# A change to a kernel

A Trainium2 kernel in Tile for eight cores. Each change is traced through the code before it is run; then its result is given, and at the end why.

## The inputs

From the reference program:

~~~python
kernel_name = 'mk_prb_d1_jaxref_r8_7908f4'
~~~

The reference program's inputs, by name, type and shape, before any split over the cores:

~~~text
L0_attn_x: bfloat16 [16, 512, 128]
L0_attn_Wqkv: bfloat16 [384, 128]
L0_attn_Wout: bfloat16 [128, 128]
L0_ffn_Wq: bfloat16 [128, 128]
L0_ffn_Wk_c: bfloat16 [128, 32]
L0_ffn_Wv_c: bfloat16 [128, 32]
L0_ffn_Wk: bfloat16 [32, 128]
L0_ffn_Wv: bfloat16 [32, 128]
L0_ffn_Wo: bfloat16 [128, 128]
L0_ffn_W_shared_in: bfloat16 [128, 512]
L0_ffn_W_shared_out: bfloat16 [256, 128]
L0_ffn_W1_shared: bfloat16 [128, 512]
L0_ffn_W2_experts: bfloat16 [8, 256, 128]
L0_ffn_Wg_gate: bfloat16 [128, 2]
L0_ffn_We_gate: bfloat16 [128, 8]
L0_ffn_group_bias: bfloat16 [2]
L0_ffn_expert_bias: bfloat16 [8]
L0_ffn_norm1_w: bfloat16 [128]
L0_ffn_norm2_w: bfloat16 [128]
~~~

## The kernel

This version passes the check below.

~~~python
import numpy as np
from concourse import mybir
from concourse.libnrt import PhysicalAddress, get_dma_mask_from_physical, logical_to_physical_core_id
from concourse.masks import make_identity
ACT = mybir.ActivationFunctionType
ALU = mybir.AluOpType
AX = mybir.AxisListType
BF = mybir.dt.bfloat16
F32 = mybir.dt.float32
EPS = 1e-6
SCALE = float(1.0 / np.sqrt(8.0))
SAFE = 70.0
EXP_FLOOR = float(np.exp(-50.0))
AV_LAG = 300
def input_shard_spec():
    return {"L0_attn_x": (("core_a", "core_b", "hbm"), None, None)}
def _tables():
    inv = 1.0 / 10000.0 ** (np.arange(0, 8, 2, dtype=np.float32) / 8)
    ang = np.arange(512, dtype=np.float32)[:, None] * inv[None, :]
    d = (np.arange(128) % 8) // 2
    a = ang[:, d].T.reshape(128, 128, 4).transpose(0, 2, 1).reshape(128, 512)
    rope = np.stack([np.cos(a), np.sin(a)], 1).astype(np.float32)
    cf = np.zeros((128, 64), np.float32)
    ones = np.zeros((128, 4, 32), np.float32)
    blk = np.zeros((128, 16), np.float32)
    for i in range(8):
        cf[(np.arange(128) % 64) // 8 == i, i] = 1
    cf[8::16, 21] = EPS
    for i in range(4):
        ones[:, i, 8 * i:8 * i + 8] = 1
        for j in range(4):
            cf[:, 32 + 4 * i + j] = j < i
            cf[:, 48 + 4 * i + j] = j > i
    blk[np.arange(128), np.arange(128) // 8] = 1
    sel = np.zeros((128, 2, 128), np.float32)
    for j in range(4):
        for th in range(2):
            for tt in range(2):
                for d in range(8):
                    sel[8 * (4 * j + 2 * th + tt) + d, th, 32 * j + 16 * tt + d] = 1
    return rope, cf, np.concatenate([ones.reshape(128, 128), blk, sel.reshape(128, 256)], 1)
def kernel(tc, ins, outs):
    nc = tc.nc
    V, S, T, G = nc.vector, nc.scalar, nc.tensor, nc.gpsimd
    x_d = ins["L0_attn_x"]
    import ml_dtypes
    rope_np, cf_np, cb_np = _tables()
    rope_d = nc.inline_tensor(rope_np.reshape(128, 1024), name="rope_c")
    f32_d = nc.inline_tensor(cf_np, name="f32_c")
    pad = np.zeros((128, 2, 2048), ml_dtypes.bfloat16)
    for h in range(2):
        pad[32 * h + 8::64, h] = 1
    pad_d = nc.inline_tensor(pad.reshape(128, 4096), name="pad_c")
    bf_d = nc.inline_tensor(cb_np.astype(ml_dtypes.bfloat16), name="bf_c")
    with tc.sbuf_pool(name="cst", bufs=1) as cst, tc.sbuf_pool(name="wk", bufs=2) as wk, \
            tc.sbuf_pool(name="kp", bufs=1) as kp, \
            tc.sbuf_pool(name="ep", bufs=10) as ep, \
            tc.psum_pool(name="ps_e", bufs=2) as ps_e, tc.psum_pool(name="ps_a", bufs=1) as ps_a, \
            tc.psum_pool(name="ps_w", bufs=2) as ps_w, tc.psum_pool(name="ps_f", bufs=1) as ps_f:
        def ftile(dt=F32):
            t = ps_f.tile([128, 2048 // (2 if dt == BF else 4)], dt, name="fps", tag="f")
            return t
        def wtile(dt=F32, n=512, name="w"):
            t = ps_w.tile([128, 2048 // (2 if dt == BF else 4)], dt, name="wps", tag="w")
            return t
        x_sb = cst.tile([128, 2, 4, 128], BF, name="x_sb")
        nc.sync.dma_start(out=x_sb[:, 0], in_=x_d[0].rearrange("(p a) d -> p a d", a=4))
        nc.sync.dma_start(out=x_sb[:, 1], in_=x_d[1].rearrange("(p a) d -> p a d", a=4))
        wkvc = cst.tile([128, 64], BF, name="wkvc")
        nc.scalar.dma_start(out=wkvc[:, 0:32], in_=ins["L0_ffn_Wk_c"][:, :])
        nc.sync.dma_start(out=wkvc[:, 32:64], in_=ins["L0_ffn_Wv_c"][:, :])
        wkv = cst.tile([64, 2, 128], BF, name="wkv")
        G.memset(wkv[:], 0.0)
        ident = cst.tile([128, 128], BF, name="ident")
        make_identity(nc, ident[:])
        mhalf = cst.tile([128, 4], F32, name="mhalf")
        G.memset(mhalf[:], -0.5)
        identf = cst.tile([128, 128], F32, name="identf")
        make_identity(nc, identf[:])
        one_r = cst.tile([1, 128], BF, name="one_r")
        G.memset(one_r[:], 1.0)
        nc.scalar.dma_start(out=wkv[0:32, 0, :], in_=ins["L0_ffn_Wk"][:, :])
        nc.sync.dma_start(out=wkv[32:64, 1, :], in_=ins["L0_ffn_Wv"][:, :])
        gate = []
        def fetch(out, src, eng=nc.sync):
            d = eng.dma_start(out=out, in_=src)
            if gate:
                tc.add_manual_dep(d.ins, gate[0].ins.name,
                                  mybir.DependencyInfo(mybir.DependencyClass.NoSync, mybir.DependencyReason.DATA), reason="later")
        def load(name, shape, src, eng=nc.sync):
            t = cst.tile(shape, BF, name=name)
            fetch(t[:], src, eng)
            return t
        w2 = cst.tile([128, 7, 128], BF, name="w2")
        nc.scalar.dma_start(out=w2[:, 0, :], in_=ins["L0_ffn_Wq"][:, :])
        wqkv = load("wqkv", [128, 3, 128], ins["L0_attn_Wqkv"].rearrange("(a p) d -> p a d", p=128))
        wout = load("wout", [128, 128], ins["L0_attn_Wout"][:, :])
        rope = cst.tile([128, 2, 512], F32, name="rope")
        nc.sync.dma_start(out=rope[:].rearrange("p a t -> p (a t)"), in_=rope_d[:, :])
        cf = cst.tile([128, 64], F32, name="cf")
        nc.sync.dma_start(out=cf[:], in_=f32_d[:, :])
        cb = load("cb", [128, 400], bf_d[:, :])
        ones_i = cb[:, 0:128].rearrange("p (i k) -> p i k", i=4)
        blk = cb[:, 128:144]
        sel = cb[:, 144:400].rearrange("p (h k) -> p h k", h=2)
        vpad = []
        for k in range(4):
            vp = cst.tile([128, 4, 4, 2, 96], BF, name=f"vpad{k}")
            vpad.append(vp)
        q4s = [cst.tile([128, 4, 512], BF, name=f"q4{b}") for b in range(2)]
        k4s = [None, None]
        def zero(t, pat):
            G.memset(t[:].rearrange(pat).bitcast(mybir.dt.uint32), 0)
        def clear(vp):
            zero(vp, "p a b c d -> p (a b c d)")
            G.memset(vp[:].rearrange("p a j h (t c) -> p (a j h) t c", c=48)[:, :, :, 8:9], 1.0)
        xnf = cst.tile([128, 2, 4, 128], F32, name="xnf")
        xn = cst.tile([128, 2, 2, 4, 128], BF, name="xn")
        xnT = cst.tile([128, 2, 2, 512], BF, name="xnT")
        def rsqrt_small(out, in_, add):
            t = wk.tile([128, 4], F32, name="rs_t")
            V.tensor_scalar(t[:], in_, scalar1=add, scalar2=None, op0=ALU.add)
            G.tensor_tensor(out, t[:], mhalf[:], op=ALU.pow)
        norms = {}
        def statistics(b):
            st = wk.tile([128, 4, 6], F32, name="st")
            ag = wk.tile([128, 4, 2], F32, name="ag")
            for a in range(4):
                V.bn_stats(st[:, a, :], x_sb[:, b, a, :])
            for a in range(4):
                V.bn_aggr(ag[:, a, :], st[:, a, :])
            rs = wk.tile([128, 4], F32, name="rs")
            rsqrt_small(rs[:], ag[:, :, 1], 1e-5)
            norms[b] = ag, rs
        def layer_norm(b):
            ag, rs = norms[b]
            for a in range(4):
                (G if b else V).tensor_scalar(xnf[:, b, a, :], x_sb[:, b, a, :], scalar1=ag[:, a, 0:1], scalar2=rs[:, a:a + 1],
                                              op0=ALU.subtract, op1=ALU.mult)
            (G if b else V).tensor_copy(xn[:, b, 0], xnf[:, b])
            (G if b else V).tensor_tensor(xn[:, b, 1], xnf[:, b], xn[:, b, 0], op=ALU.subtract)
            for h in range(2):
                tp = wtile(BF)
                for a in range(4):
                    norms["mm", b, h] = T.transpose(tp[:, 128 * a:128 * a + 128], xn[:, b, h, a, :], ident[:])
                (V.tensor_copy if h == 0 or b else S.copy)(xnT[:, b, h, :], tp[:, 0:512])
        def weights2():
            wkvcT = cst.tile([64, 128], BF, name="wkvcT")
            tp = wtile(BF)
            T.transpose(tp[0:64, 0:128], wkvc[:], ident[:])
            V.tensor_copy(wkvcT[:], tp[0:64, 0:128])
            pw = wtile()
            T.matmul(pw[:, 0:256], lhsT=wkvcT[:], rhs=wkv[:].rearrange("p a b -> p (a b)"), start=True, stop=True)
            S.copy(w2[:, 2, :], pw[:, 0:128])
            S.copy(w2[:, 6, :], pw[:, 128:256])
            V.tensor_tensor(w2[:, 4, :], pw[:, 0:128], w2[:, 2, :], op=ALU.subtract)
            for s in (0, 2, 4):
                src = w2[:, s, :].rearrange("p (h t) -> p h t", t=2)
                dst = w2[:, s + 1, :].rearrange("p (h t) -> p h t", t=2)
                S.mul(dst[:, :, 0:1], src[:, :, 1:2], -1.0)
                S.copy(dst[:, :, 1:2], src[:, :, 0:1])
        wT = cst.tile([128, 4, 128], BF, name="wT")
        def weights1():
            tp = ftile(BF)
            for a in range(4):
                mm = T.transpose(tp[:, 128 * a:128 * a + 128], wqkv[:, a, :] if a < 3 else wout[:], ident[:])
                tc.add_manual_dep(mm.ins, norms["mm", 0, 0].ins.name,
                                  mybir.DependencyInfo(mybir.DependencyClass.NoSync, mybir.DependencyReason.DATA), reason="order")
            S.copy(wT[:].rearrange("p a b -> p (a b)"), tp[:, 0:512])
        wpad = cst.tile([128, 2, 2, 128], BF, name="wpad")
        def weights_out():
            p = wtile()
            for n, w in ((0, wo[:]), (1, wT[:, 3, :])):
                for th in range(2):
                    T.matmul(p[:, 256 * n + 128 * th:256 * n + 128 * th + 128], lhsT=sel[:, th, :], rhs=w, start=True, stop=True)
            V.tensor_copy(wpad[:].rearrange("p n h d -> p (n h d)"), p[:])
        nb = cst.tile([128, 2, 128], F32, name="nb")
        def weights_ffn():
            pn = ftile()
            T.matmul(pn[:, 0:256], lhsT=one_r[:], rhs=n12[:].rearrange("p a b -> p (a b)"), start=True, stop=True)
            V.tensor_copy(nb[:].rearrange("p a b -> p (a b)"), pn[:, 0:256])
        def queries_keys(at, b, copy=V.tensor_copy, tile=wtile):
            hi, lo = xnT[:, b, 0, :], xnT[:, b, 1, :]
            qT = cst.tile([128, 512], BF, name=f"qT{at}{b}")
            kT = cst.tile([128, 512], BF, name=f"kT{at}{b}")
            for which, dst in ((0, qT), (1, kT)):
                if at == 0:
                    p = tile()
                    T.matmul(p[:], lhsT=wT[:, which, :], rhs=hi, start=True, stop=True)
                    copy(dst[:], p[:])
                else:
                    tt = []
                    for r in range(2):
                        p = wtile()
                        mm = [(2 * which + r, hi), (2 * which + r, lo)] + ([(4 + r, hi)] if which else [])
                        for n, (wi, xx) in enumerate(mm):
                            T.matmul(p[:], lhsT=w2[:, wi, :], rhs=xx, start=(n == 0), stop=(n == len(mm) - 1))
                        t = wk.tile([128, 512], F32, name=f"rope{r}", tag=("th", "u")[r])
                        V.tensor_tensor(t[:], p[:], rope[:, r, :], op=ALU.mult)
                        tt.append(t)
                    (G if b else V).tensor_tensor(dst[:], tt[0][:], tt[1][:], op=ALU.add)
            return qT, kT
        def head_values(at, b):
            vp = vpad[2 * at + b]
            p = wtile()
            for kc in range(4):
                T.matmul(p[:, 128 * kc:128 * kc + 128], lhsT=xnT[:, b, 0, 128 * kc:128 * kc + 128],
                         rhs=(wT[:, 2, :] if at == 0 else w2[:, 6, :]), start=True, stop=True)
            copy = S.copy if b == 0 else V.tensor_copy
            dst = vp[:].rearrange("p a j h (t c) -> p (a j h) t c", c=48)
            copy(dst[:, :, :, 0:8], p[:].rearrange("p (a t d) -> p a t d", t=2, d=8))
            return vp
        def masked(b, kT):
            km = kp.tile([128, 8, 512], BF, name=f"km{b}", tag=f"kk{2 * b}")
            for i in (0, 4, 1, 5, 2, 6, 3, 7):
                (G if b else V).tensor_scalar(km[:, i, :], kT[:], scalar1=cf[:, i:i + 1], scalar2=None, op0=ALU.mult)
            return km
        def spread(b, qT, kT, name, slot):
            for src, n in ((qT, "q"), (kT, "k")):
                bounce = tc.dram_tile([128, 512], BF, name=f"{n}d{name}{b}")
                nc.sync.dma_start(out=bounce[:, :], in_=src[:])
                for g in range(4):
                    dst = q4s[slot] if n == "q" else k4s[slot][g % 2]
                    d = nc.sync.dma_start(out=dst[32 * g:32 * g + 8, :, :],
                                          in_=bounce[32 * g:32 * g + 32, :].rearrange("(t d) f -> d t f", t=4))
            return d
        def rowmax(b, name, ts, slot, more=False, last=False):
            q4, k4 = q4s[slot], k4s[slot]
            for t in ts:
                mp = wk.tile([128, 16], BF, name="mp")
                for qc in range(4):
                    for n, g in enumerate((0, 2, 1, 3)):
                        p = ftile() if more and (4 * qc + n) % 3 == 2 else wtile()
                        r = slice(64 * (g // 2), 64 * (g // 2) + 64)
                        T.matmul(p[:], lhsT=q4[r, t, 128 * qc:128 * qc + 128], rhs=k4[g % 2][r, t, :], start=True, stop=True)
                        V.tensor_reduce(mp[:, 4 * g + qc:4 * g + qc + 1], p[:], op=ALU.max, axis=AX.X, negate=True)
                tp = wtile(BF)
                if last:
                    for qc in range(4):
                        T.transpose(tp[0:4, 128 * qc:128 * qc + 128], mp[:, qc:16:4], ident[:])
                    mT = wk.tile([4, 512], BF, name="mT4")
                    with tc.high_priority():
                        S.copy(mT[:], tp[0:4, 0:512])
                    nc.sync.dma_start(out=q4[8:128:32, t, :], in_=mT[:])
                    continue
                T.transpose(tp[0:16, 0:128], mp[:], ident[:])
                mT = wk.tile([16, 128], BF, name="mT")
                V.tensor_copy(mT[:], tp[0:16, 0:128])
                bounce = tc.dram_tile([16, 128], BF, name=f"md{name}{b}{t}")
                nc.sync.dma_start(out=bounce[:, :], in_=mT[:])
                nc.sync.dma_start(out=q4[8:128:32, t, :], in_=bounce[:, :].rearrange("(g c) f -> g (c f)", g=4))
        def attend(at, b, vp, plain=None, clip=False, slot=0, before=None, final=False, tile=None):
            num = {}
            def scores(t, kc):
                es = []
                for h in range(2):
                    p = ps_e.tile([128, 2, 512], F32, name="pe")
                    for gg in range(2):
                        cs = slice(128 * kc, 128 * kc + 128)
                        r = slice(64 * gg, 64 * gg + 64)
                        if plain is not None:
                            l, rr = plain[1][r, 4 * h + t, cs], plain[0][r, :]
                        else:
                            l, rr = k4s[slot][h][r, t, cs], q4s[slot][r, t, :]
                        T.matmul(p[:, gg, :], lhsT=l, rhs=rr, start=True, stop=True)
                    e = ep.tile([128, 2, 512], BF, name="e")
                    last = S.activation(e[:].rearrange("p a b -> p (a b)"), p[:].rearrange("p a b -> p (a b)"), ACT.Exp, scale=SCALE)
                    if clip:
                        on_pool = h == 0 and kc % 2 == 0 and not (final and t == 3)
                        last = (G if on_pool else V).tensor_scalar(e[:], e[:], scalar1=EXP_FLOOR, scalar2=None, op0=ALU.max)
                    es.append(e)
                return t, kc, es, last
            def values(t, kc, es, last):
                th, tt = t // 2, t % 2
                if th not in num:
                    n = tile() if tile else ps_a.tile([128, 512], F32, name="num")
                    num[th] = n
                todo = [(num[th], lambda j: vp[:, kc, j, th, 32 * tt:32 * tt + 32], tt == 0 and kc == 0, tt == 1 and kc == 3)]
                for dst, lhs, start, stop in todo:
                    first = None
                    for j in range(4):
                        with tc.high_priority(offset=None if first else -AV_LAG):
                            mm = T.matmul(dst[32 * j:32 * j + 32, :], lhsT=lhs(j), rhs=es[j % 2][:, j // 2, :], start=start, stop=stop)
                        kind = mybir.DependencyClass.NoSync if first else mybir.DependencyClass.Sync
                        tc.add_manual_dep(mm.ins, (first or last).ins.name, mybir.DependencyInfo(kind, mybir.DependencyReason.DATA),
                                          reason="the four heads' products side by side")
                        first = first or mm
            def normalize(th):
                fast = b != at and th == 1
                nS = wk.tile([128, 512], F32, name="nS")
                with tc.high_priority():
                    if at == 0:
                        S.activation(nS[:], num[th][:], ACT.Identity, bias=cf[:, 21:22])
                    else:
                        S.copy(nS[:], num[th][:])
                if fast:
                    def later():
                        rp = wtile()
                        for a in range(4):
                            T.transpose(rp[:, 128 * a:128 * a + 128], nS[:, 128 * a:128 * a + 128], identf[:])
                        rv = rp[:].rearrange("p (a h d) -> p a h d", a=4, h=8)
                        rc = wk.tile([128, 4, 8], F32, name="rc")
                        V.reciprocal(rc[:], rv[:, :, :, 8])
                        oN = wk.tile([128, 4, 8, 16], BF, name="oN")
                        V.tensor_tensor(oN[:], rv, rc[:].unsqueeze(3).to_broadcast([128, 4, 8, 16]), op=ALU.mult)
                        tp = ftile(BF)
                        for a in range(4):
                            T.transpose(tp[:, 128 * a:128 * a + 128], oN[:, a].rearrange("p h d -> p (h d)"), ident[:])
                        oT = cst.tile([128, 512], BF, name=f"oT{at}{b}{th}")
                        V.tensor_copy(oT[:], tp[:, 0:512])
                        return oT, wpad[:, 1 - at, th, :]
                    return later
                d1 = tc.dram_tile([8, 512], F32, name=f"d1{at}{b}{th}")
                d2 = tc.dram_tile([8, 512], F32, name=f"d2{at}{b}{th}")
                dC = wk.tile([128, 32], F32, name="dC")
                rS = wk.tile([128, 512], F32, name="rS", tag="rS")
                nc.sync.dma_start(out=d1[:, :], in_=nS[8:128:16, :])
                nc.sync.dma_start(out=dC[:], in_=d1[:].rearrange("h (s c) -> (h s) c", s=16))
                V.reciprocal(dC[:], dC[:])
                nc.sync.dma_start(out=d2[:].rearrange("h (s c) -> (h s) c", s=16), in_=dC[:])
                nc.sync.dma_start(out=rS[:], in_=d2[:].unsqueeze(1).to_broadcast([8, 16, 512]))
                oT = cst.tile([128, 512], BF, name=f"oT{at}{b}{th}")
                G.tensor_tensor(oT[:], nS[:], rS[:], op=ALU.mult)
                return oT, wpad[:, 1 - at, th, :]
            out = []
            def flush(held):
                values(*held)
                if held[0] % 2 == 1 and held[1] == 3:
                    out.append(normalize(held[0] // 2))
            held = []
            for t in range(4):
                while final and t == 3 and held:
                    flush(held.pop(0))
                yield
                if before:
                    before(t)
                for kc in range(4):
                    held.append(scores(t, kc))
                    if len(held) > (2 if clip else 1):
                        flush(held.pop(0))
            while held:
                flush(held.pop(0))
            return out
        def ready(parts):
            return [x() if callable(x) else x for x in parts]
        def run(gen):
            while True:
                try:
                    next(gen)
                except StopIteration as e:
                    return e.value
        def project(p, parts):
            for a in range(4):
                for n, (oT, w) in enumerate(parts):
                    T.matmul(p[:, 128 * a:128 * a + 128], lhsT=oT[:, 128 * a:128 * a + 128], rhs=w, start=(n == 0), stop=(n == len(parts) - 1))
        def rms_stat(y):
            ms = wk.tile([128, 4], F32, name="ms")
            junk = wk.tile([128, 128], F32, name="junk")
            for a in range(4):
                V.scalar_tensor_tensor(junk[:], y[:, a, :], 1.0 / 128.0, y[:, a, :], op0=ALU.mult, op1=ALU.mult, accum_out=ms[:, a:a + 1])
            rs = wk.tile([128, 4], F32, name="rs2")
            rsqrt_small(rs[:], ms[:], EPS)
            return rs
        def ffn(b, oT, res, early=True):
            p = ftile()
            project(p, oT)
            y = wk.tile([128, 4, 128], F32, name="y", tag="y")
            V.tensor_tensor(y[:], p[:].rearrange("p (a d) -> p a d", a=4), xnf[:, b], op=ALU.add)
            rs = rms_stat(y)
            x2f = wk.tile([128, 4, 128], F32, name="x2f")
            x2 = wk.tile([128, 4, 128], BF, name="x2")
            x2l = wk.tile([128, 4, 128], BF, name="x2l")
            for a in range(4):
                V.scalar_tensor_tensor(x2f[:, a, :], y[:, a, :], rs[:, a:a + 1], nb[:, 0, :], op0=ALU.mult, op1=ALU.mult)
            V.tensor_copy(x2[:], x2f[:])
            G.tensor_tensor(x2l[:], x2f[:], x2[:], op=ALU.subtract)
            x2T = wk.tile([128, 2, 512], BF, name="x2T")
            tp = ftile(BF)
            for n, xx in enumerate((x2, x2l)):
                for a in range(4):
                    T.transpose(tp[:, 512 * n + 128 * a:512 * n + 128 * a + 128], xx[:, a, :], ident[:])
                with tc.high_priority():
                    S.copy(x2T[:, n], tp[:, 512 * n:512 * n + 512])
            x2T, x2lT = x2T[:, 0], x2T[:, 1]
            pg = ftile()
            for a in range(4):
                o = pg[:, 16 * a:16 * a + 10]
                T.matmul(o, lhsT=x2T[:, 128 * a:128 * a + 128], rhs=wg[:], start=True, stop=False)
                T.matmul(o, lhsT=x2lT[:, 128 * a:128 * a + 128], rhs=wg[:], start=False, stop=False)
                T.matmul(o, lhsT=one_r[:], rhs=gb[:], start=False, stop=True)
            L = wk.tile([128, 4, 16], F32, name="L")
            V.tensor_copy(L[:, :, 0:10], pg[:, 0:64].rearrange("p (a e) -> p a e", a=4)[:, :, 0:10])
            def sm(n, name):
                return wk.tile([128, 4, n], F32, name=name)
            d, s0, nd, eg, Eg, mx, ex, den = sm(1, "gd"), sm(1, "gs0"), sm(1, "gnd"), sm(1, "geg"), sm(4, "gE"), sm(1, "gmx"), sm(4, "gex"), sm(1, "gden")
            V.tensor_tensor(d[:], L[:, :, 8:9], L[:, :, 9:10], op=ALU.subtract)
            V.tensor_scalar(s0[:], d[:], scalar1=0.0, scalar2=None, op0=ALU.is_ge)
            V.scalar_tensor_tensor(nd[:], d[:], -1.0, d[:], op0=ALU.mult, op1=ALU.min)
            with tc.high_priority():
                S.activation(eg[:], nd[:], ACT.Exp)
            V.tensor_tensor(Eg[:], L[:, :, 0:4], L[:, :, 4:8], op=ALU.subtract)
            V.tensor_tensor(Eg[:], Eg[:], s0[:].to_broadcast([128, 4, 4]), op=ALU.mult)
            V.tensor_tensor(Eg[:], Eg[:], L[:, :, 4:8], op=ALU.add)
            V.tensor_reduce(mx[:], Eg[:], op=ALU.max, axis=AX.X)
            V.tensor_tensor(Eg[:], Eg[:], mx[:].to_broadcast([128, 4, 4]), op=ALU.subtract)
            with tc.high_priority():
                S.activation(ex[:], Eg[:], ACT.Exp)
            V.tensor_reduce(den[:], ex[:], op=ALU.add, axis=AX.X)
            V.scalar_tensor_tensor(den[:], eg[:], 1.0, den[:], op0=ALU.add, op1=ALU.mult)
            V.reciprocal(den[:], den[:])
            ge, gt = wk.tile([128, 4, 4, 4], F32, name="gge"), wk.tile([128, 4, 4, 4], F32, name="ggt")
            ej = ex[:].unsqueeze(2).to_broadcast([128, 4, 4, 4])
            ei = ex[:].unsqueeze(3).to_broadcast([128, 4, 4, 4])
            lo = cf[:, 32:48].rearrange("p (i j) -> p i j", i=4).unsqueeze(1).to_broadcast([128, 4, 4, 4])
            up = cf[:, 48:64].rearrange("p (i j) -> p i j", i=4).unsqueeze(1).to_broadcast([128, 4, 4, 4])
            V.tensor_tensor(ge[:], ej, ei, op=ALU.is_ge)
            V.tensor_tensor(gt[:], ej, ei, op=ALU.is_gt)
            V.tensor_tensor(ge[:], ge[:], lo, op=ALU.mult)
            V.tensor_tensor(gt[:], gt[:], up, op=ALU.mult)
            V.tensor_tensor(ge[:], ge[:], gt[:], op=ALU.add)
            rk = sm(4, "grk")
            V.tensor_reduce(rk[:], ge[:], op=ALU.add, axis=AX.X)
            V.scalar_tensor_tensor(ex[:], rk[:], 1.5, ex[:], op0=ALU.is_lt, op1=ALU.mult)
            V.tensor_tensor(ex[:], ex[:], den[:].to_broadcast([128, 4, 4]), op=ALU.mult)
            w8 = sm(8, "gw8")
            V.tensor_tensor(w8[:, :, 0:4], ex[:], s0[:].to_broadcast([128, 4, 4]), op=ALU.mult)
            V.tensor_tensor(w8[:, :, 4:8], ex[:], w8[:, :, 0:4], op=ALU.subtract)
            yield
            hT = wk.tile([128, 2, 2, 512], BF, name="hT")
            for s, w in ((0, wsi), (1, w1s)):
                for c in range(2):
                    pb = ftile()
                    T.matmul(pb[:], lhsT=w[:, 256 + 128 * c:384 + 128 * c], rhs=x2T, start=True, stop=True)
                    u = wk.tile([128, 512], F32, name="u", tag="u")
                    with tc.high_priority():
                        S.mul(u[:], pb[:], 0.5)
                    pa = ftile()
                    T.matmul(pa[:], lhsT=w[:, 128 * c:128 * c + 128], rhs=x2T, start=True, stop=True)
                    th = wk.tile([128, 512], F32, name="th", tag="th")
                    with tc.high_priority():
                        S.activation(th[:], pa[:], ACT.Tanh, scale=0.5)
                    V.scalar_tensor_tensor(th[:], th[:], 1.0, pa[:], op0=ALU.add, op1=ALU.mult)
                    G.tensor_tensor(hT[:, s, c, :], th[:], u[:], op=ALU.mult)
            yield
            f = wk.tile([128, 4, 128], F32, name="f", tag="y")
            ms = wk.tile([128, 4], F32, name="ms")
            for a in range(4):
                cs = slice(128 * a, 128 * a + 128)
                z = wk.tile([128, 8, 128], BF, name="z")
                for hf in range(2):
                    py = ftile()
                    for c in range(2):
                        T.matmul(py[:], lhsT=hT[:, 1, c, cs], rhs=w2e[:, c, 4 * hf:4 * hf + 4, :].rearrange("p e d -> p (e d)"),
                                 start=(c == 0), stop=(c == 1))
                    if hf:
                        for e in range(4):
                            with tc.high_priority():
                                S.activation(z[:, 4 + e, :], py[:, 128 * e:128 * e + 128], ACT.Copy, scale=w8[:, a, 4 + e:5 + e])
                        continue
                    V.tensor_tensor(z[:, 0:4, :], py[:].rearrange("p (e d) -> p e d", e=4),
                                    w8[:, a, 0:4].unsqueeze(2).to_broadcast([128, 4, 128]), op=ALU.mult)
                pf = ftile()
                o = pf[:, 0:128]
                T.matmul(o, lhsT=ident[:], rhs=x2[:, a, :], start=True, stop=False)
                for c in range(2):
                    T.matmul(o, lhsT=hT[:, 0, c, cs], rhs=wso[:, c, :], start=False, stop=False)
                for e in range(8):
                    T.matmul(o, lhsT=ident[:], rhs=z[:, e, :], start=False, stop=(e == 7))
                junk = wk.tile([128, 128], F32, name="junk")
                with tc.high_priority():
                    S.copy(f[:, a, :], o)
                    S.activation(junk[:], f[:, a, :], ACT.Square, scale=float(128.0 ** -0.5), accum_out=ms[:, a:a + 1])
            rs = wk.tile([128, 4], F32, name="rs2")
            rsqrt_small(rs[:], ms[:], EPS)
            for a in range(4):
                V.scalar_tensor_tensor(res[:, a, :], f[:, a, :], rs[:, a:a + 1], nb[:, 1, :], op0=ALU.mult, op1=ALU.mult)
            V.tensor_tensor(res[:], res[:], x_sb[:, b], op=ALU.add)
        every = [None, None]
        mine = cst.tile([128, 2, 512], BF, name="mine")
        def finish(b, oT, res):
            p = ftile()
            project(p, oT)
            V.tensor_tensor(mine[:, b, :], p[:], res[:].rearrange("p a d -> p (a d)"), op=ALU.add)
        def send(cc, b):
            n = None
            for arm in tc.SwitchCoreId([mybir.EngineType.Pool], n=128):
                rank = arm.logical % 8
                if rank == 0:
                    if b == 0:
                        cc.wait_entry_barrier(synchronizes=[every[0][:], every[1][:]])
                    G.dma_start(out=every[b][:, 0, :], in_=mine[:, b, :])
                    me = arm.pa.phys
                    total = sum(bin(get_dma_mask_from_physical(logical_to_physical_core_id(arm.logical + r), me)).count("1")
                                for r in range(1, 8))
                    cc.wait_inc(cc.sems[b], total, acquire=[every[b][:]])
                else:
                    to = PhysicalAddress.from_phys(logical_to_physical_core_id(arm.logical - rank))
                    cc.remote_dma(every[b][:, rank, :], mine[:, b, :], remote_sem=cc.sems[b], pid=to.pnc, routing_id=to.rid,
                                  dma_engine_mask=get_dma_mask_from_physical(arm.pa.phys, to.phys))
        with tc.block(schedule_with_timeline_sim=True):
            clear(vpad[2])
            statistics(0)
            with tc.high_priority():
                weights2()
            statistics(1)
            k4b = [kp.tile([128, 8, 512], BF, name=f"k4{b}", tag=f"kq{b}") for b in range(2)]
            for b in range(2):
                k4s[b] = [k4b[b][:, 4 * h:4 * h + 4, :] for h in range(2)]
            layer_norm(0)
            a2, a1, res, o1 = [None] * 2, [None] * 2, [None] * 2, [None] * 2
            nc.sync.dma_start(out=k4b[0][:].rearrange("p a t -> p (a t)"), in_=pad_d[:, :])
            qk = queries_keys(1, 0)
            weights1()
            zero(q4s[0], "p a b -> p (a b)")
            a1[0] = queries_keys(0, 0, S.copy, ftile)
            gate.append(spread(0, *a1[0], "a", 0))
            wo = load("wo", [128, 128], ins["L0_ffn_Wo"][:, :])
            n12 = cst.tile([1, 2, 128], BF, name="n12")
            fetch(n12[0:1, 0, :], ins["L0_ffn_norm1_w"].rearrange("(o e) -> o e", o=1))
            fetch(n12[0:1, 1, :], ins["L0_ffn_norm2_w"].rearrange("(o e) -> o e", o=1))
            wg = cst.tile([128, 10], BF, name="wg")
            fetch(wg[:, 0:8], ins["L0_ffn_We_gate"][:, :])
            fetch(wg[:, 8:10], ins["L0_ffn_Wg_gate"][:, :])
            gb = cst.tile([1, 10], BF, name="gb")
            fetch(gb[0:1, 0:8], ins["L0_ffn_expert_bias"].rearrange("(o e) -> o e", o=1))
            fetch(gb[0:1, 8:10], ins["L0_ffn_group_bias"].rearrange("(o e) -> o e", o=1))
            clear(vpad[0])
            clear(vpad[0])
            wsi = load("wsi", [128, 512], ins["L0_ffn_W_shared_in"][:, :])
            w1s = load("w1s", [128, 512], ins["L0_ffn_W1_shared"][:, :])
            wso = load("wso", [128, 2, 128], ins["L0_ffn_W_shared_out"].rearrange("(c p) d -> p c d", p=128))
            w2e = cst.tile([128, 2, 8, 128], BF, name="w2e")
            for c in range(2):
                nc.sync.dma_start(out=w2e[:, c], in_=ins["L0_ffn_W2_experts"][:, 128 * c:128 * c + 128, :].rearrange("e p d -> p e d"))
            km = [masked(0, qk[1]), None]
            a2[0] = qk + (head_values(1, 0),)
            a1[0] += (head_values(0, 0),)
            o2 = [run(attend(1, 0, a2[0][2], (a2[0][0], km[0]))), None]
            layer_norm(1)
            qk = queries_keys(1, 1)
            fetch(k4b[1][:].rearrange("p a t -> p (a t)"), pad_d[:, :])
            zero(q4s[1], "p a b -> p (a b)")
            clear(vpad[3])
            a2[1] = qk + (head_values(1, 1),)
            km[1] = masked(1, qk[1])
            rowmax(0, "a", [0], 0, True)
            a1[1] = queries_keys(0, 1)
            spread(1, *a1[1], "a", 1)
            clear(vpad[1])
            a1[1] += (head_values(0, 1),)
            rowmax(0, "a", [1], 0, True)
            for b in range(2):
                r = cst.tile([128, 4, 128], F32, name=f"res{b}")
                res[b] = r
            weights_out()
            weights_ffn()
            g = attend(1, 1, a2[1][2], (a2[1][0], km[1]))
            next(g)
            next(g)
            ffn0 = ffn(0, ready(o2[0]), res[0])
            next(ffn0)
            rowmax(0, "a", [2], 0)
            next(g)
            next(ffn0)
            next(g)
            rowmax(0, "a", [3], 0)
            o2[1] = run(g)
            for b in range(2):
                ev = kp.tile([128, 8, 512], BF, name=f"every{b}", tag=f"kk{2 * b}")
                every[b] = ev
                nc.sync.dma_start(out=ev[:], in_=x_sb[:, 0].rearrange("p a d -> p (a d)").unsqueeze(1).to_broadcast([128, 8, 512]))
            run(ffn0)
            g = attend(0, 0, a1[0][2], clip=True)
            next(g)
            next(g)
            pn2 = wtile()
            for b in range(2):
                for w in range(2):
                    sq = wk.tile([128, 512], BF, name="sq")
                    G.tensor_tensor(sq[:], a2[b][w][:], a2[b][w][:], op=ALU.mult)
                    for kc in range(4):
                        o = 16 * (4 * (2 * b + w) + kc)
                        T.matmul(pn2[:, o:o + 16], lhsT=sq[:, 128 * kc:128 * kc + 128], rhs=blk, start=True, stop=True)
            mx2 = cst.tile([128, 4, 16], F32, name="mx2")
            V.tensor_reduce(mx2[:], pn2[:, 0:256].rearrange("p (w k h) -> p w h k", w=4, k=4), op=ALU.max, axis=AX.X)
            pt2 = wtile()
            T.transpose(pt2[0:64, 0:128], mx2[:].rearrange("p w h -> p (w h)"), identf[:])
            mxh = cst.tile([64, 1], F32, name="mxh")
            V.tensor_reduce(mxh[:], pt2[0:64, 0:128], op=ALU.max, axis=AX.X)
            pt3 = wtile()
            T.transpose(pt3[0:1, 0:64], mxh[:], identf[0:64, 0:64])
            mxr = cst.tile([1, 2, 2, 16], F32, name="mxr")
            V.tensor_copy(mxr[:].rearrange("o b w h -> o (b w h)"), pt3[0:1, 0:64])
            mxp = cst.tile([1, 2, 16], F32, name="mxp")
            V.tensor_tensor(mxp[:], mxr[:, :, 0, :], mxr[:, :, 1, :], op=ALU.mult)
            mx1 = cst.tile([1, 1], F32, name="mx1")
            V.tensor_reduce(mx1[:], mxp[:].rearrange("o b h -> o (b h)"), op=ALU.max, axis=AX.X)
            flag = cst.tile([1, 1], mybir.dt.int32, name="flag")
            V.tensor_scalar(flag[:], mx1[:], scalar1=(SAFE / SCALE) ** 2, scalar2=None, op0=ALU.is_gt)
            next(g)
            ffn1 = ffn(1, o2[1], res[1])
            next(ffn1)
            o1[0] = run(g)
            last = attend(0, 1, a1[1][2], clip=True, slot=1, final=True, before=lambda t: t < 3 and rowmax(1, "a", [t], 1))
            next(ffn1)
            next(last)
            next(last)
            run(ffn1)
            next(last)
            next(last)
            rowmax(1, "a", [3], 1, last=True)
        unsafe = nc.values_load(flag[0:1, 0:1], min_val=0, max_val=1)
        with tc.For_i(0, unsafe, 1):
            for b in range(2):
                spread(b, a2[b][0], a2[b][1], "b", 0)
                oT = ready(run(attend(1, b, a2[b][2], before=lambda t: rowmax(b, "b", [t], 0), tile=ftile)))
                run(ffn(b, oT, res[b], False))
        with tc.collective(replica_groups=[list(range(8))], shared_outs=[every[0][:], every[1][:]], sems=2) as cc:
            finish(0, o1[0], res[0])
            send(cc, 0)
            o1[1] = ready(run(last))
            finish(1, o1[1], res[1])
            send(cc, 1)
        od = outs[0].rearrange("(r b) (p a) d -> p b r (a d)", b=2, a=4)
        for b in range(2):
            (nc.sync if b == 0 else nc.scalar).dma_start(out=od[:, b], in_=every[b][:])
~~~

## The check

Each version is built for the chip and then run in the instruction-level simulator with its race detector on. The run must end, and the outputs must be finite and agree with the reference within bounds. A version can fail by a data race, a semaphore race, a deadlock, NaN or inf, wrong values, a read of memory that it has not written, or a refusal by the build. The simulator fills memory that was never written with NaN and refuses most reads of bytes that still belong to an earlier tile. Tile gives a tile its slot at its first write; tiles of one tag take their slots in the order in which the code first writes them, while other ready work may be reordered; a deadlock over slots is found when the kernel is built. The race detector takes semaphore waits and drains, with what follows from them, as order. Queue order serves between TensorE's matmuls and transposes, except in the row-tile case below; on another engine it does not order a compute instruction's write after an earlier compute instruction's read, whatever the distance. It also counts as data races, when nothing orders them, two engines on one PSUM bank and 32-partition quadrant, reads included; two matmuls from different row tiles of one tiling mode into one bank and quadrant; and two Pool instructions in which different Q7 cores both read or both write the same 16 partitions, the cores being counted from each operand's start partition. A wait on an engine's compute instruction covers its earlier compute instructions. Most reads of SBUF or PSUM bytes last written under another tensor's name are refused, padding included.

## Change 1, to the kernel above

~~~diff
--- before.py
+++ after.py
@@ -79,6 +79,8 @@
         make_identity(nc, identf[:])
         one_r = cst.tile([1, 128], BF, name="one_r")
         G.memset(one_r[:], 1.0)
+        one_c = cst.tile([16, 1], BF, name="one_c")
+        G.memset(one_c[:], 1.0)
         nc.scalar.dma_start(out=wkv[0:32, 0, :], in_=ins["L0_ffn_Wk"][:, :])
         nc.sync.dma_start(out=wkv[32:64, 1, :], in_=ins["L0_ffn_Wv"][:, :])
         gate = []
@@ -104,11 +106,18 @@
         blk = cb[:, 128:144]
         sel = cb[:, 144:400].rearrange("p (h k) -> p h k", h=2)
         vpad = []
-        for k in range(4):
+        for k in range(3):
             vp = cst.tile([128, 4, 4, 2, 96], BF, name=f"vpad{k}")
             vpad.append(vp)
-        q4s = [cst.tile([128, 4, 512], BF, name=f"q4{b}") for b in range(2)]
-        k4s = [None, None]
+        vpad.insert(1, vpad[1])
+        q4s = [cst.tile([128, 4, 512], BF, name=f"q4{i}") for i in range(3)]
+        k4b = [kp.tile([128, 8, 512], BF, name=f"k4{i}", tag=f"kq{i}") for i in range(3)]
+        q4s.append(q4s[0])
+        k4b.append(k4b[0])
+        k4s = [[k[:, 4 * h:4 * h + 4, :] for h in range(2)] for k in k4b]
+        V.memset(k4b[0][:].rearrange("p a t -> p (a t)").bitcast(mybir.dt.uint32), 0)
+        for h in range(2):
+            nc.scalar.dma_start(out=k4b[0][8 + 32 * h:128:64, 4 * h:4 * h + 4, :].rearrange("p t f -> p (t f)"), in_=pad_d[8 + 32 * h:128:64, 2048 * h:2048 * h + 2048])
         def zero(t, pat):
             G.memset(t[:].rearrange(pat).bitcast(mybir.dt.uint32), 0)
         def clear(vp):
@@ -195,11 +204,36 @@
                         mm = [(2 * which + r, hi), (2 * which + r, lo)] + ([(4 + r, hi)] if which else [])
                         for n, (wi, xx) in enumerate(mm):
                             T.matmul(p[:], lhsT=w2[:, wi, :], rhs=xx, start=(n == 0), stop=(n == len(mm) - 1))
+                        if r == 0:
+                            sq = wk.tile([128, 512], BF, name="sq")
+                            with tc.high_priority():
+                                S.activation(sq[:], p[:], ACT.Square)
+                            squares[b, which] = sq
                         t = wk.tile([128, 512], F32, name=f"rope{r}", tag=("th", "u")[r])
                         V.tensor_tensor(t[:], p[:], rope[:, r, :], op=ALU.mult)
                         tt.append(t)
                     (G if b else V).tensor_tensor(dst[:], tt[0][:], tt[1][:], op=ALU.add)
             return qT, kT
+        squares, flags = {}, []
+        def bound(b):
+            mx = cst.tile([16, 2], F32, name=f"mx{b}")
+            with tc.high_priority():
+                for w in range(2):
+                    p = wtile()
+                    T.matmul(p[0:16, :], lhsT=blk, rhs=squares[b, w][:], start=True, stop=True)
+                    V.tensor_reduce(mx[:, w:w + 1], p[0:16, :], op=ALU.max, axis=AX.X)
+                V.tensor_tensor(mx[:, 0:1], mx[:, 0:1], mx[:, 1:2], op=ALU.mult)
+                over = cst.tile([16, 1], BF, name=f"over{b}")
+                V.tensor_scalar(over[:], mx[:, 0:1], scalar1=(SAFE / SCALE) ** 2, scalar2=None, op0=ALU.is_gt)
+                p = wtile()
+                T.matmul(p[0:1, 0:1], lhsT=over[:], rhs=one_c[:], start=True, stop=True)
+                flag = cst.tile([1, 1], mybir.dt.int32, name=f"flag{b}")
+                V.tensor_scalar(flag[:], p[0:1, 0:1], scalar1=0.5, scalar2=None, op0=ALU.is_gt)
+            flags.append(flag)
+        def shift_if_needed(b):
+            unsafe = nc.values_load(flags[b][0:1, 0:1], min_val=0, max_val=1)
+            with tc.For_i(0, unsafe, 1):
+                rowmax(b, "b", range(4), 2 * b)
         def head_values(at, b):
             vp = vpad[2 * at + b]
             p = wtile()
@@ -210,11 +244,6 @@
             dst = vp[:].rearrange("p a j h (t c) -> p (a j h) t c", c=48)
             copy(dst[:, :, :, 0:8], p[:].rearrange("p (a t d) -> p a t d", t=2, d=8))
             return vp
-        def masked(b, kT):
-            km = kp.tile([128, 8, 512], BF, name=f"km{b}", tag=f"kk{2 * b}")
-            for i in (0, 4, 1, 5, 2, 6, 3, 7):
-                (G if b else V).tensor_scalar(km[:, i, :], kT[:], scalar1=cf[:, i:i + 1], scalar2=None, op0=ALU.mult)
-            return km
         def spread(b, qT, kT, name, slot):
             for src, n in ((qT, "q"), (kT, "k")):
                 bounce = tc.dram_tile([128, 512], BF, name=f"{n}d{name}{b}")
@@ -249,8 +278,9 @@
                 bounce = tc.dram_tile([16, 128], BF, name=f"md{name}{b}{t}")
                 nc.sync.dma_start(out=bounce[:, :], in_=mT[:])
                 nc.sync.dma_start(out=q4[8:128:32, t, :], in_=bounce[:, :].rearrange("(g c) f -> g (c f)", g=4))
-        def attend(at, b, vp, plain=None, clip=False, slot=0, before=None, final=False, tile=None):
+        def attend(at, b, vp, before=None, final=False):
             num = {}
+            clip, slot = at == 0, 2 * b + 1 - at
             def scores(t, kc):
                 es = []
                 for h in range(2):
@@ -258,11 +288,7 @@
                     for gg in range(2):
                         cs = slice(128 * kc, 128 * kc + 128)
                         r = slice(64 * gg, 64 * gg + 64)
-                        if plain is not None:
-                            l, rr = plain[1][r, 4 * h + t, cs], plain[0][r, :]
-                        else:
-                            l, rr = k4s[slot][h][r, t, cs], q4s[slot][r, t, :]
-                        T.matmul(p[:, gg, :], lhsT=l, rhs=rr, start=True, stop=True)
+                        T.matmul(p[:, gg, :], lhsT=k4s[slot][h][r, t, cs], rhs=q4s[slot][r, t, :], start=True, stop=True)
                     e = ep.tile([128, 2, 512], BF, name="e")
                     last = S.activation(e[:].rearrange("p a b -> p (a b)"), p[:].rearrange("p a b -> p (a b)"), ACT.Exp, scale=SCALE)
                     if clip:
@@ -273,7 +299,7 @@
             def values(t, kc, es, last):
                 th, tt = t // 2, t % 2
                 if th not in num:
-                    n = tile() if tile else ps_a.tile([128, 512], F32, name="num")
+                    n = ps_a.tile([128, 512], F32, name="num")
                     num[th] = n
                 todo = [(num[th], lambda j: vp[:, kc, j, th, 32 * tt:32 * tt + 32], tt == 0 and kc == 0, tt == 1 and kc == 3)]
                 for dst, lhs, start, stop in todo:
@@ -497,23 +523,30 @@
                     to = PhysicalAddress.from_phys(logical_to_physical_core_id(arm.logical - rank))
                     cc.remote_dma(every[b][:, rank, :], mine[:, b, :], remote_sem=cc.sems[b], pid=to.pnc, routing_id=to.rid,
                                   dma_engine_mask=get_dma_mask_from_physical(arm.pa.phys, to.phys))
+        def fill(b):
+            ev = kp.tile([128, 8, 512], BF, name=f"every{b}", tag=f"ev{b}")
+            every[b] = ev
+            nc.sync.dma_start(out=ev[:], in_=x_sb[:, 0].rearrange("p a d -> p (a d)").unsqueeze(1).to_broadcast([128, 8, 512]))
         with tc.block(schedule_with_timeline_sim=True):
-            clear(vpad[2])
+            zero(q4s[0], "p a b -> p (a b)")
             statistics(0)
             with tc.high_priority():
                 weights2()
             statistics(1)
-            k4b = [kp.tile([128, 8, 512], BF, name=f"k4{b}", tag=f"kq{b}") for b in range(2)]
-            for b in range(2):
-                k4s[b] = [k4b[b][:, 4 * h:4 * h + 4, :] for h in range(2)]
             layer_norm(0)
             a2, a1, res, o1 = [None] * 2, [None] * 2, [None] * 2, [None] * 2
-            nc.sync.dma_start(out=k4b[0][:].rearrange("p a t -> p (a t)"), in_=pad_d[:, :])
-            qk = queries_keys(1, 0)
+            clear(vpad[2])
+            a2[0] = queries_keys(1, 0)
+            gate.append(spread(0, *a2[0], "b", 0))
+            bound(0)
             weights1()
-            zero(q4s[0], "p a b -> p (a b)")
             a1[0] = queries_keys(0, 0, S.copy, ftile)
-            gate.append(spread(0, *a1[0], "a", 0))
+            fetch(k4b[1][:].rearrange("p a t -> p (a t)"), pad_d[:, :])
+            zero(q4s[1], "p a b -> p (a b)")
+            spread(0, *a1[0], "a", 1)
+            a2[0] += (head_values(1, 0),)
+        shift_if_needed(0)
+        with tc.block(schedule_with_timeline_sim=True):
             wo = load("wo", [128, 128], ins["L0_ffn_Wo"][:, :])
             n12 = cst.tile([1, 2, 128], BF, name="n12")
             fetch(n12[0:1, 0, :], ins["L0_ffn_norm1_w"].rearrange("(o e) -> o e", o=1))
@@ -525,96 +558,69 @@
             fetch(gb[0:1, 0:8], ins["L0_ffn_expert_bias"].rearrange("(o e) -> o e", o=1))
             fetch(gb[0:1, 8:10], ins["L0_ffn_group_bias"].rearrange("(o e) -> o e", o=1))
             clear(vpad[0])
-            clear(vpad[0])
             wsi = load("wsi", [128, 512], ins["L0_ffn_W_shared_in"][:, :])
             w1s = load("w1s", [128, 512], ins["L0_ffn_W1_shared"][:, :])
             wso = load("wso", [128, 2, 128], ins["L0_ffn_W_shared_out"].rearrange("(c p) d -> p c d", p=128))
             w2e = cst.tile([128, 2, 8, 128], BF, name="w2e")
             for c in range(2):
                 nc.sync.dma_start(out=w2e[:, c], in_=ins["L0_ffn_W2_experts"][:, 128 * c:128 * c + 128, :].rearrange("e p d -> p e d"))
-            km = [masked(0, qk[1]), None]
-            a2[0] = qk + (head_values(1, 0),)
             a1[0] += (head_values(0, 0),)
-            o2 = [run(attend(1, 0, a2[0][2], (a2[0][0], km[0]))), None]
+            g = attend(1, 0, a2[0][2])
+            next(g)
+            next(g)
             layer_norm(1)
-            qk = queries_keys(1, 1)
-            fetch(k4b[1][:].rearrange("p a t -> p (a t)"), pad_d[:, :])
-            zero(q4s[1], "p a b -> p (a b)")
+            a2[1] = queries_keys(1, 1)
+            fetch(k4b[2][:].rearrange("p a t -> p (a t)"), pad_d[:, :])
+            zero(q4s[2], "p a b -> p (a b)")
             clear(vpad[3])
-            a2[1] = qk + (head_values(1, 1),)
-            km[1] = masked(1, qk[1])
-            rowmax(0, "a", [0], 0, True)
+            spread(1, *a2[1], "b", 2)
+            bound(1)
+            next(g)
+            rowmax(0, "a", [0], 1, True)
+            next(g)
+            a2[1] += (head_values(1, 1),)
             a1[1] = queries_keys(0, 1)
-            spread(1, *a1[1], "a", 1)
-            clear(vpad[1])
+            o2 = [run(g), None]
+            weights_out()
+            weights_ffn()
+        shift_if_needed(1)
+        with tc.block(schedule_with_timeline_sim=True):
+            nc.sync.dma_start(out=q4s[0][8:128:32, :, :], in_=pad_d[0:4, 0:2048].rearrange("p (t f) -> p t f", t=4))
+            spread(1, *a1[1], "a", 3)
             a1[1] += (head_values(0, 1),)
-            rowmax(0, "a", [1], 0, True)
+            rowmax(0, "a", [1], 1, True)
             for b in range(2):
                 r = cst.tile([128, 4, 128], F32, name=f"res{b}")
                 res[b] = r
-            weights_out()
-            weights_ffn()
-            g = attend(1, 1, a2[1][2], (a2[1][0], km[1]))
+            g = attend(1, 1, a2[1][2])
             next(g)
             next(g)
             ffn0 = ffn(0, ready(o2[0]), res[0])
             next(ffn0)
-            rowmax(0, "a", [2], 0)
+            rowmax(0, "a", [2], 1)
             next(g)
             next(ffn0)
             next(g)
-            rowmax(0, "a", [3], 0)
+            rowmax(0, "a", [3], 1)
             o2[1] = run(g)
-            for b in range(2):
-                ev = kp.tile([128, 8, 512], BF, name=f"every{b}", tag=f"kk{2 * b}")
-                every[b] = ev
-                nc.sync.dma_start(out=ev[:], in_=x_sb[:, 0].rearrange("p a d -> p (a d)").unsqueeze(1).to_broadcast([128, 8, 512]))
+            fill(0)
             run(ffn0)
-            g = attend(0, 0, a1[0][2], clip=True)
-            next(g)
-            next(g)
-            pn2 = wtile()
-            for b in range(2):
-                for w in range(2):
-                    sq = wk.tile([128, 512], BF, name="sq")
-                    G.tensor_tensor(sq[:], a2[b][w][:], a2[b][w][:], op=ALU.mult)
-                    for kc in range(4):
-                        o = 16 * (4 * (2 * b + w) + kc)
-                        T.matmul(pn2[:, o:o + 16], lhsT=sq[:, 128 * kc:128 * kc + 128], rhs=blk, start=True, stop=True)
-            mx2 = cst.tile([128, 4, 16], F32, name="mx2")
-            V.tensor_reduce(mx2[:], pn2[:, 0:256].rearrange("p (w k h) -> p w h k", w=4, k=4), op=ALU.max, axis=AX.X)
-            pt2 = wtile()
-            T.transpose(pt2[0:64, 0:128], mx2[:].rearrange("p w h -> p (w h)"), identf[:])
-            mxh = cst.tile([64, 1], F32, name="mxh")
-            V.tensor_reduce(mxh[:], pt2[0:64, 0:128], op=ALU.max, axis=AX.X)
-            pt3 = wtile()
-            T.transpose(pt3[0:1, 0:64], mxh[:], identf[0:64, 0:64])
-            mxr = cst.tile([1, 2, 2, 16], F32, name="mxr")
-            V.tensor_copy(mxr[:].rearrange("o b w h -> o (b w h)"), pt3[0:1, 0:64])
-            mxp = cst.tile([1, 2, 16], F32, name="mxp")
-            V.tensor_tensor(mxp[:], mxr[:, :, 0, :], mxr[:, :, 1, :], op=ALU.mult)
-            mx1 = cst.tile([1, 1], F32, name="mx1")
-            V.tensor_reduce(mx1[:], mxp[:].rearrange("o b h -> o (b h)"), op=ALU.max, axis=AX.X)
-            flag = cst.tile([1, 1], mybir.dt.int32, name="flag")
-            V.tensor_scalar(flag[:], mx1[:], scalar1=(SAFE / SCALE) ** 2, scalar2=None, op0=ALU.is_gt)
+            g = attend(0, 0, a1[0][2])
+            next(g)
+            next(g)
             next(g)
             ffn1 = ffn(1, o2[1], res[1])
             next(ffn1)
             o1[0] = run(g)
-            last = attend(0, 1, a1[1][2], clip=True, slot=1, final=True, before=lambda t: t < 3 and rowmax(1, "a", [t], 1))
+            fill(1)
+            last = attend(0, 1, a1[1][2], final=True, before=lambda t: t < 3 and rowmax(1, "a", [t], 3))
             next(ffn1)
             next(last)
             next(last)
             run(ffn1)
             next(last)
             next(last)
-            rowmax(1, "a", [3], 1, last=True)
-        unsafe = nc.values_load(flag[0:1, 0:1], min_val=0, max_val=1)
-        with tc.For_i(0, unsafe, 1):
-            for b in range(2):
-                spread(b, a2[b][0], a2[b][1], "b", 0)
-                oT = ready(run(attend(1, b, a2[b][2], before=lambda t: rowmax(b, "b", [t], 0), tile=ftile)))
-                run(ffn(b, oT, res[b], False))
+            rowmax(1, "a", [3], 3, last=True)
         with tc.collective(replica_groups=[list(range(8))], shared_outs=[every[0][:], every[1][:]], sems=2) as cc:
             finish(0, o1[0], res[0])
             send(cc, 0)
~~~

### Trace

1. Hunks in order.
 - `one_c` [16,1] BF, a Pool memset.
 - Three `vpad` tiles with an alias, three `q4` and three `k4` tiles (tags kq0 to kq2), each list with a fourth alias entry. `k4b[0]` gets a Vector memset and two Scalar-queue DMAs.
 - `queries_keys`: a Square of `p` into `sq`. New `bound` (three `wtile` each, `mx`, `over`, `flag`) and `shift_if_needed` (a `For_i` around `rowmax`).
 - `masked` goes; `attend` loses `plain`, `tile`, `clip` and `slot`, and derives the last two.
 - `fill` with tags ev0 and ev1. The block becomes three, with a loop after the first and the second; the old norm code and final loop go.

2. Aliases. `vpad.insert(1, vpad[1])` on [v0,v1,v2] gives [v0,v1,v1,v2], so indices 1 and 2 are v1 and 3 is v2. Entry 3 of `q4s`, `k4b` and `k4s` is entry 0. `slot = 2 * b + 1 - at` gives (1,0) slot 0, (0,0) slot 1, (1,1) slot 2, (0,1) slot 3, which is tile 0. `spread` calls with "b",0; "a",1; "b",2; "a",3 agree, and `rowmax` uses 1, 3 and `2 * b`.

3. Is every byte of each k4 tile written? `k4b[0]`: 4096 BF as 2048 uint32 zeros, then for h=0 partitions 8 and 72, columns 0 to 2047; for h=1 partitions 40 and 104, columns 2048 to 4095. `pad[32 * h + 8::64, h] = 1` holds ones at exactly those places. The destination is dim-0 stepped and contiguous inside. `k4b[1]` and `k4b[2]` get all of `pad_d`. All three `q4` tiles are zeroed before their `spread`. Memset, DMA and spread overlap in one tile, and Tile tracks the write order.

4. Does the unmasked product equal the masked one? Old: mask i = 4h+t in half gg, head 8gg+4h+t. New: `k4s[slot][h][r, t, cs]` holds rows of g=2gg+h filled from rows 32g+8t onward, head 4g+t = 8gg+4h+t. The other k rows are zero, so the other q rows of the 64 drop out. Row 8 pairs a one in k with zero in q, or with the negated maximum after the loop. Values agree.

5. Reuse of tile 0 for (0,1). If the first loop ran, row 8 of `q4s[0]` holds maxima. The reset copies `pad_d[0:4, 0:2048]`: rows 0 to 3 of h=0, whose first one sits at row 8, so zeros, 4x4x512 on both sides. All of `attend(1, 0)` was issued in the previous block by `o2 = [run(g), None]`, so its reads precede this write under Tile's tracked dependency. `rowmax(1, "a", [0], 3)` then sees a clean row, and k's ones survive `spread`, which writes only rows 32g to 32g+7.

6. v1 reuse. `clear(vpad[2])` runs in block one; columns 8 of each 48 are ones. `head_values(1, 0)` fills 0:8; `attend(1, 0)` ends in block two; `head_values(0, 1)` overwrites 0:8 in block three. Zeros and ones persist. The dropped second `clear(vpad[0])` repeated the first. `vpad[3]` is cleared before `head_values(1, 1)`.

7. Can Square on Scalar and `V.tensor_tensor(t[:], p[:]...)` meet in one bank? Both read the same `p` and reads count. Tile serializes two engines on one bank within a tensor, so an edge orders them. The same applies to `bound`, where only Vector reads after TensorE writes.

8. `bound` shapes. `lhsT=blk` [128,16], rhs [128,512], output [16,512] fp32: one bank. `mx` columns 0 and 1 are both written on 16 partitions. `over` [16,1] times `one_c` [16,1] gives [1,1]; 0.5 thresholds a count of heads into int32 0 or 1, within `values_load` limits. Rotation keeps each head's norm, so squares before rope bound the same product, as the old code did after rope. Pool never touches PSUM here. `sq` has two slots: (0,0) and (0,1) are consumed by `bound(0)` before (1,0) and (1,1) are written.

9. Space. PSUM pools are unchanged: 4+1+2+1 = 8 banks. SBUF in bytes, roughly: constants 88,000 (three `vpad` 18,432, three `q4` 12,288), `wk` about 28,100 x 2 = 56,200, `kp` 5 x 8,192 = 40,960, `ep` 20,480. That is near 205,700 against about 208 KiB, about 7 KiB free. The previous version was about 6 KiB smaller.

10. Slots across the loops. Before the first loop nothing of `attend` has started. `ag` and `rs` of `statistics(1)` stay live over it for `layer_norm(1)`; the loop body writes only `mp`, `mT`, `wps` and DRAM tiles. Over the second, `nS` of (1,0) th=1 stays live for `later`, again under a tag the loop does not use. The earlier version kept `num` of `last` live over its loop. Does `ready(o2[0])` read before a new `nS` needs that slot? It is issued before the third `next(g)` of `attend(1, 1)`, and that is where its first `normalize` falls.

11. Deadlock over `w`, `f` or `num`. In block two the `w` order is head_values, layer norm, four projections, three of `bound`, rowmax, head_values, two projections, weights_out. Each is evacuated by an instruction depending only on earlier writes. `rowmax(0, "a", [0], 1, True)` needs slot 1, spread in block one. `num` th=1 waits for the `nS` copy of th=0, issued earlier in code. No cycle shows. In block three the `num` of `last` follows `run(g)` of (0,0).

12. `gate`: loads such as `wo` now sit in block two with a NoSync edge to a DMA of block one. Program order already satisfies it; how the builder treats a NoSync edge whose source lies in an earlier block is not in the printed lines.

13. Removed waits. The old loop stood between the block and the collective; now only tracked dependencies do. `mine`, `res`, `o1[0]` and `every[b]` are tiles, and `send` still has `wait_entry_barrier(synchronizes=[every[0][:], every[1][:]])` after both fills. `every` has its own tags, so its fill no longer waits for a km reader. `weights_out` follows the load of `wo`, and `wpad` is first read in block three.

14. Engine rules. `one_c` starts at partition 0, so the Q7 cores match those of the other memsets. The k4 Scalar DMAs are plain two-partition copies. The K=16 matmul writes its own PSUM tile, with a Vector read between slot users.

15. Weighing: no certain fault was found. The riskiest new access is the reuse of tile 0 for (0,1), closed by the zeroing DMA `q4s[0][8:128:32, :, :]` and Tile's ordering after `run(g)`. Remaining doubt lies in the cross-block NoSync edge and in tiles live over two loops. A pass is forecast.

Verdict before the run: it passes the check (chance of passing: 75 in 100).

### Result

The version passed the check.

## Why change 1 passed

A near version deadlocked:

~~~text
concourse.bass_interp.DeadlockException: Deadlock detected!
Tile every1_1858 (needed by I-1859, InstDMACopy from kernel.py::603) is waiting for a slot of tag 'kq2' of pool 'kp' (bufs=1); all of that tag's slots are held by k42_166.
If the tiles on a line above must be live at the same time, raise bufs= for their tag or give some of them another tag.
Core 0 deadlocked waiting for tile slot every1_1858 (space=SB, bytes=1048576, tag=Some("kq2_kp_101")) in instruction I-1859
~~~

From that version to this one (the hunks that bear on the fault; 3 others are left out):

~~~diff
--- before.py
+++ after.py
@@ -107,9 +107,12 @@
         sel = cb[:, 144:400].rearrange("p (h k) -> p h k", h=2)
         vpad = []
-        for k in range(4):
+        for k in range(3):
             vp = cst.tile([128, 4, 4, 2, 96], BF, name=f"vpad{k}")
             vpad.append(vp)
-        q4s = [cst.tile([128, 4, 512], BF, name=f"q4{i}") for i in range(4)]
-        k4b = [kp.tile([128, 8, 512], BF, name=f"k4{i}", tag=f"kq{i}") for i in range(4)]
+        vpad.insert(1, vpad[1])
+        q4s = [cst.tile([128, 4, 512], BF, name=f"q4{i}") for i in range(3)]
+        k4b = [kp.tile([128, 8, 512], BF, name=f"k4{i}", tag=f"kq{i}") for i in range(3)]
+        q4s.append(q4s[0])
+        k4b.append(k4b[0])
         k4s = [[k[:, 4 * h:4 * h + 4, :] for h in range(2)] for k in k4b]
         V.memset(k4b[0][:].rearrange("p a t -> p (a t)").bitcast(mybir.dt.uint32), 0)
@@ -521,4 +524,8 @@
                     cc.remote_dma(every[b][:, rank, :], mine[:, b, :], remote_sem=cc.sems[b], pid=to.pnc, routing_id=to.rid,
                                   dma_engine_mask=get_dma_mask_from_physical(arm.pa.phys, to.phys))
+        def fill(b):
+            ev = kp.tile([128, 8, 512], BF, name=f"every{b}", tag=f"ev{b}")
+            every[b] = ev
+            nc.sync.dma_start(out=ev[:], in_=x_sb[:, 0].rearrange("p a d -> p (a d)").unsqueeze(1).to_broadcast([128, 8, 512]))
         with tc.block(schedule_with_timeline_sim=True):
             zero(q4s[0], "p a b -> p (a b)")
@@ -598,8 +604,5 @@
             rowmax(0, "a", [3], 1)
             o2[1] = run(g)
-            for b in range(2):
-                ev = kp.tile([128, 8, 512], BF, name=f"every{b}", tag=f"kq{2 * b}")
-                every[b] = ev
-                nc.sync.dma_start(out=ev[:], in_=x_sb[:, 0].rearrange("p a d -> p (a d)").unsqueeze(1).to_broadcast([128, 8, 512]))
+            fill(0)
             run(ffn0)
             g = attend(0, 0, a1[0][2])
@@ -610,4 +613,5 @@
             next(ffn1)
             o1[0] = run(g)
+            fill(1)
             last = attend(0, 1, a1[1][2], final=True, before=lambda t: t < 3 and rowmax(1, "a", [t], 3))
             next(ffn1)
~~~

The easiest place to break is the buffer that the collective fills, `every1`. In the near version it was written as `tag=f"kq{2 * b}"`, so `every1` took tag `kq2`, which has one slot, held by `k42`. The message names that pair: "all of that tag's slots are held by k42_166".

`k42` is `k4b[2]`, first written in the second block by `fetch(k4b[2]...)`-type code. It is read again in the third block by `attend(1, 1, a2[1][2])`, whose slot is 2. `every1` was also written in the third block. `every0`, on `kq0`, is not named; after the second block nothing in the near version reads `k40`.

The passing version has `tag=f"ev{b}"`, so neither `every` tile asks for a slot that a key tile has held. Room for two further 8,192-byte slots comes from the aliases. `vpad.insert(1, vpad[1])` saves 6,144 bytes, `q4s.append(q4s[0])` 4,096, and `k4b.append(k4b[0])` one `kp` slot.

The rule that one slot serves one live tile comes from the message. Why the release of `k42` did not come in time is not named; likely it is tied to the tile living across blocks and the loop.

On a chip. No chip run of this version is shown, and a pass in the simulator leaves that open.

The trace in hindsight. Step 13, "`every` has its own tags", touches the deciding point, but only as a lost wait; no step asked which tile would hold the slot if a key tag were reused. Step 11's deadlock check covers `w`, `num` and the spread, not the `kp` tags.

Step 10 is false where it says of the third `next(g)` that "that is where its first `normalize` falls". With a lag of one, block (1, 3) is flushed after the scores of t=2, kc=0, which the fourth `next(g)` runs. Step 10 is also false where it says that the loop body writes only `mp`, `mT`, `wps` and DRAM tiles: the last DMA of `rowmax` also writes row 8 of each group in `q4s[2 * b]`, as step 5 assumes. That tile is not newly allocated there, so the slot argument stands.

The result settles step 12's doubt over the NoSync edge into an earlier block, which rested on a guess, and step 9's space estimate.

To carry over. When a kernel is cut into several blocks with loops between them, check for each single-slot tag which tile holds it and where that tile is last read, before giving the tag to a later buffer.
